# A change to a kernel

A Trainium2 kernel in raw Bass. Each change is traced through the code before it is run; then its result is given, and at the end why.

## The inputs

From the reference program:

~~~python
kernel_name = 'mk_gnn_resnorm_d4_gnn_r32_eda0b3'
~~~

The reference program's inputs, by name, type and shape:

~~~text
x: float32 [3125, 64]
src: int32 [100000]
dst: int32 [100000]
edge_attr_16: float32 [100000, 16]
edge_attr_64: float32 [100000, 64]
edge_attr_9: float32 [100000, 9]
edge_type_64: int32 [100000]
edge_weight1: float32 [100000, 1]
L0_gnn_W_l: float32 [64, 64]
L0_gnn_b_l: float32 [64]
L0_gnn_W_r: float32 [64, 64]
L0_gnn_b_r: float32 [64]
L0_gnn_W_e: float32 [16, 64]
L0_gnn_att: float32 [4, 16]
L0_gnn_bias: float32 [64]
L0_gnn_gamma: float32 [64]
L0_gnn_beta: float32 [64]
L1_gnn_Wq: float32 [64, 128]
L1_gnn_Cqk: float32 [64, 9, 128]
L1_gnn_Cv: float32 [64, 9, 128]
L1_gnn_k_w1: float32 [64, 64]
L1_gnn_k_b1: float32 [64]
L1_gnn_k_w2: float32 [64, 128]
L1_gnn_k_b2: float32 [128]
L1_gnn_v_w1: float32 [64, 64]
L1_gnn_v_b1: float32 [64]
L1_gnn_v_w2: float32 [64, 128]
L1_gnn_v_b2: float32 [128]
L1_gnn_W_out: float32 [128, 64]
L1_gnn_W_self: float32 [64, 64]
L1_gnn_gamma: float32 [64]
L1_gnn_beta: float32 [64]
L2_gnn_Wq: float32 [64, 64]
L2_gnn_bq: float32 [64]
L2_gnn_Wk: float32 [64, 64]
L2_gnn_bk: float32 [64]
L2_gnn_Wv: float32 [64, 64]
L2_gnn_bv: float32 [64]
L2_gnn_Wo: float32 [64, 64]
L2_gnn_bo: float32 [64]
L2_gnn_Wf: float32 [64, 64]
L2_gnn_bf: float32 [64]
L2_gnn_gamma: float32 [64]
L2_gnn_beta: float32 [64]
L3_gnn_basis: float32 [64, 64, 64]
L3_gnn_comp: float32 [64, 64]
L3_gnn_bias: float32 [64]
L3_gnn_res_w: float32 [64, 64]
L3_gnn_res_b: float32 [64]
L3_gnn_gamma: float32 [64]
L3_gnn_beta: float32 [64]
~~~

## The kernel

This version passes the check below. Parts that the changes do not touch are left out, as marked.

~~~python
import concourse.bass as bass
from concourse import mybir
from contextlib import ExitStack
F32 = mybir.dt.float32
I32 = mybir.dt.int32
BF16 = mybir.dt.bfloat16
F32R = mybir.dt.float32r
ALU = mybir.AluOpType
ACT = mybir.ActivationFunctionType
AX = mybir.AxisListType
NODES, EDGES, D = 3125, 100000, 64
P = 128
K = 25
NP = NODES // K
NPAD = P * K
C = 8
J = 784
NCH = J // C
# ... lines 19 to 22 left out
HEADS = [4, 8, 4, 4]
SUMS = [68, 136, 68, 64]
ROW = [s + h for s, h in zip(SUMS, HEADS)]
NEG = -1.0e30
GROUPS = [(k, min(4, K - k)) for k in range(0, K, 4)]
assert NP * K == NODES and NCH % 2 == 0 and EPAD >= EDGES
# ... lines 29 to 39 left out
def graph_kernel(nc, x, dst_shifted, src, ea16t, ea64t, ea9t, etype, ew, w64, we8, cfix, w1, w2, b1, b2, wout, vecs, basis,
# ... lines 41 to 50 left out
    carry_tabs = [dram(f"carry{l}", [NPAD, ROW[l]]) for l in range(4)]
# ... lines 52 to 60 left out
    with top:
# ... lines 62 to 71 left out
        ONES = sb("ONES", [P, P])
# ... lines 73 to 80 left out
        SC = [sb(f"SC{b}", [P, max(ROW), 1 + C]) for b in range(2)]
# ... lines 82 to 87 left out
        def phase_semaphore(name):
            sem = nc.alloc_semaphore(unique(name))
# ... lines 90 to 95 left out
        def over_nodes(v, n=NP):
            return v[0:n, :].unsqueeze(1).to_broadcast([n, K, v.shape[1]])
        class Steps:
            def __init__(self, eng, sem, base=0):
                self.eng, self.sem, self.base, self.n = eng, sem, base, 0
            def do(self, ins):
                ins.then_inc(self.sem, 1)
                self.n += 1
                return ins
            def wait(self, back=0):
                self.eng.wait_ge(self.sem, self.base + (self.n - back))
            def then(self, ins):
                self.do(ins)
                self.wait()
        def chunks(eng, step, peeled=2):
            for t in range(peeled):
                step(t, t // 2, t % 2, t == 0, False)
            with eng.Fori(peeled // 2, NCH // 2 - 1) as n:
                step(n * 2, n, 0, False, False)
                step(n * 2 + 1, n, 1, False, False)
            step(NCH - 2, NCH // 2 - 1, 0, False, False)
            step(NCH - 1, NCH // 2 - 1, 1, False, True)
        def all_chunks(step):
            for t in range(NCH):
                step(t, t // 2, t % 2, t == 0, t == NCH - 1)
        def wait(eng, sem, value):
            if not isinstance(value, int) or value > 0:
                eng.wait_ge(sem, value)
                if eng is nc.sync and not isinstance(value, int):
                    eng.sem_inc(parked, 1)
# ... lines 126 to 135 left out
        def null_carries(sp, l, part):
            k0, k1 = K * part // NULL_PARTS[l], K * (part + 1) // NULL_PARTS[l]
            sp.dma_start(carry_tabs[l].rearrange("(p k) f -> p k f", k=K)[:, k0:k1, :],
                         NULL[:, sum(ROW[:l]):sum(ROW[:l + 1])].unsqueeze(1).to_broadcast([P, k1 - k0, ROW[l]]))\
              .then_inc(carry_nulled[l], 16)
        segments = dst_shifted[0:EPAD].rearrange("(q s) -> q s", s=SEG)
        with ExitStack() as ctx:
# ... lines 143 to 165 left out
            with nc.Block() as block:
                @block.sync
                def _(sp):
# ... lines 169 to 181 left out
                    def blank_spread(pieces):
                        for a in pieces:
                            sp.dma_start(spread.rearrange("(p a m) f -> p a (m f)", a=BLANKS, m=56)[:, a, :]
                                         .rearrange("p (r f) -> p r f", r=4),
                                         ZERO[:, :].unsqueeze(1).to_broadcast([P, 4, 14 * 64]))\
# ... lines 187 to 198 left out
                def _(pool):
                    nc.gpsimd.memset(ONES[:, :], 1.0).then_inc(consts, 1)
# ... lines 201 to 218 left out
                def _(v):
                    st = Steps(v, dve)
# ... lines 221 to 224 left out
                    nc.vector.tensor_tensor(FD[:, :, :], IDENT[:, :].unsqueeze(2).to_broadcast([P, P, 2]),
                                            FIRSTS[:, :].unsqueeze(1).to_broadcast([P, P, 2]), ALU.mult)\
                      .then_inc(diagonal, 1)
                    v.wait_ge(firsts_out, 1)
                    for k0, k1 in SEARCH:
                        ks, n = slice(k0, k1), k1 - k0
                        below = CMP[:, 0:n * SEGS].rearrange("p (k q) -> p k q", q=SEGS)
                        st.then(nc.vector.tensor_tensor(below,
                                                        FB[:, 0:SEGS].unsqueeze(1).to_broadcast([P, n, SEGS]),
                                                        TH[:, ks].unsqueeze(2).to_broadcast([P, n, SEGS]),
# ... lines 235 to 249 left out
                    for part, (k0, k1) in enumerate(PARTS):
                        v.wait_ge(seg_in[part], 16 * (k1 - k0))
                        below = CMP[:, 0:(k1 - k0) * SEG].rearrange("p (k q) -> p k q", q=SEG)
                        st.then(nc.vector.tensor_tensor(below, GS[:, k0:k1, :],
                                                        TH[:, k0:k1].unsqueeze(2).to_broadcast([P, k1 - k0, SEG]),
# ... lines 255 to 277 left out
                def _(pe):
                    pe.wait_ge(diagonal, 1)
                    nc.tensor.matmul(FB[:, 0:SEGS], ONES[:, :], FD[:, :, :].rearrange("p q c -> p (q c)"),
# ... lines 281 to 284 left out
        def project(weights, n_out, biases, tables, keep, spread_at=None, spread_tab=spread, width=64, relations=None):
            per = 512 // n_out
            units = [(k, min(per, K - k)) for k in range(0, K, per)]
            with ExitStack() as ctx:
# ... lines 289 to 306 left out
                with nc.Block() as block:
# ... lines 308 to 336 left out
                    def _(act):
                        for g, (k0, m) in enumerate(GROUPS):
                            act.wait_ge(t_done, g + 1)
                            nc.scalar.activation(XT[:, k0 * P:(k0 + m) * P], PT[g % 2][0:64, 0:m * P], ACT.Copy)\
                              .then_inc(t_copied, 1)
                        if relations is not None:
                            for g in range(8):
                                act.wait_ge(rel_w, g + 1)
                                nc.scalar.activation(whi_all[:, :, 8 * g:8 * g + 8],
                                                     PW[g % 2][:, :].rearrange("i (o r) -> i r o", o=8), ACT.Copy)\
                                  .then_inc(rel_hi, 1)
                    @block.vector
                    def _(v):
                        if doubles:
                            nc.vector.tensor_copy(XD[:, :, :], X[:, :, :].rearrange("p k f -> p (k f)").unsqueeze(2)
                                                  .to_broadcast([P, K * D, 2])).then_inc(doubled, 1)
                        for u, (k0, m) in enumerate(units):
                            v.wait_ge(m_done, u + 1)
                            nc.vector.tensor_tensor(
                                TAB[:, k0:k0 + m, :],
                                PO[u % 4][:, 0:m * n_out].rearrange("p (k n) -> p k n", k=m),
                                biases.unsqueeze(1).to_broadcast([P, m, n_out]), ALU.add).then_inc(m_copied, 1)
# ... lines 359 to 400 left out
        class Relations:
# ... lines 402 to 468 left out
            def high(self, act, g):
                k0, m = GROUPS[g]
                act.wait_ge(self.t_done, g + 1)
                nc.scalar.activation(self.XT2[:, k0 * P:(k0 + m) * P], self.PT[g % 2][:, 0:m * P], ACT.Copy)\
                  .then_inc(self.t_high, 1)
            def keep_turned(self, act, g):
                k0, m = GROUPS[g]
                act.wait_ge(self.t_done, g + 1)
                nc.scalar.activation(self.XT[:, k0 * P:(k0 + m) * P], self.PT[g % 2][0:64, 0:m * P], ACT.Copy)\
# ... lines 478 to 484 left out
            def scalar_copies(self, act, u0, u1):
                for u in range(u0, u1):
# ... lines 487 to 492 left out
                    nc.scalar.activation(self.YS[k % 2][:, g * 512:(g + 1) * 512], self.PO[u % 6][:, :], ACT.Copy)\
# ... lines 494 to 497 left out
            def vector_copies(self, v):
# ... lines 499 to 509 left out
                for r in range(4):
                    m = min(8 * r + 8, K) - 8 * r
                    v.wait_ge(self.res_done, r + 1)
                    nc.vector.tensor_tensor(
                        KEEP[:, 8 * r:8 * r + m, :], self.PT[r % 2][:, 0:m * 64].rearrange("p (k n) -> p k n", k=m),
                        vec("res_b").unsqueeze(1).to_broadcast([P, m, 64]), ALU.add).then_inc(self.res_copied, 1)
# ... lines 516 to 530 left out
        class Edges:
            def __init__(self, ctx, layer, tables, indices):
                self.layer, self.tables, self.indices = layer, tables, indices
                self.H, self.R = HEADS[layer], SUMS[layer]
                self.FE = self.H * CH
                self.weights = self.R > self.FE
# ... lines 537 to 540 left out
                H, R = self.H, self.R
                self.MS = [SC[b][:, R:R + H, :] for b in range(2)]
                self.IDX = {n: self.pair(f"IDX_{n}", [P, C], I32) for n in indices}
                self.G = [self.pair(f"G{g}", [P, C, w]) for g, (_, w, _) in enumerate(tables)]
                if layer == 0:
                    turns = ctx.enter_context(nc.psum_tensor(unique("TURNS"), [P, 1024], F32))
                    rows_of = lambda n: turns[:, 0:n * (1 + C)].rearrange("p (r j) -> p r j", j=1 + C)
                    self.MSG, self.XI = rows_of(R), [rows_of(64)] * 2
                else:
                    self.MSG = (self.wide("MSG", R) if layer > 1 else sb("MSG", [P, R, 1 + C], F32, ctx))
                if layer == 1:
                    decays = ctx.enter_context(nc.psum_tensor(unique("DECAYS"), [P, 1024], F32))
                    self.DEC = [decays[:, 0:112 * (1 + C)].rearrange("p (r j) -> p r j", j=1 + C),
                                sb("DEC_REST", [P, R - 112, 1 + C], F32, ctx)]
                else:
                    self.DEC = self.pair("DEC", [P, R, 1 + C])
                self.OUT = self.pair("OUT", [P, C, R + H])
# ... lines 558 to 568 left out
                self.idx_in, self.attr_in, self.stored = (
                    [self.sem(f"{name}{b}") for b in range(2)] for name in ("idx_in", "attr_in", "stored"))
                self.rows_in = [[self.sem(f"rows{g}_in{b}") for b in range(2)] for g in range(len(tables))]
                self.ready, self.a_steps, self.b_steps = self.sem("ready"), self.sem("a_steps"), self.sem("b_steps")
                self.args_ready, self.exps_ready = self.sem("args_ready"), self.sem("exps_ready")
                self.decays_ready, self.scanned = self.sem("decays_ready"), self.sem("scanned")
                self.max_carried = self.sem("max_carried")
                if layer == 2:
                    self.sent = self.sem("sent")
                self.copied_out, self.weighted = self.sem("copied_out"), self.sem("weighted")
                if layer in (0, 2):
                    self.RAW = self.pair("RAW", [P, C, 64])
                    if layer == 0:
                        self.XE = self.pair("XE", [P, 64, 1 + C])
                    else:
                        self.XI = [self.wide("XI", 64)] * 2
                        rows_and_factors = ctx.enter_context(nc.psum_tensor(unique("XE"), [P, 1024], F32))
                        self.XE = [rows_and_factors[:, 0:64 * (1 + C)].rearrange("p (f j) -> p f j", j=1 + C)] * 2
                        self.EX = [rows_and_factors[:, 640 + 64 * b:704 + 64 * b]
                                   .rearrange("p (a h j) -> p a h j", a=2, h=H) for b in range(2)]
                    self.HOLD = self.pair("HOLD", [P, 64, 1 + C]) if layer == 0 else self.DEC
                    self.FIRST = sb("FIRST", [P, 64], F32, ctx)
# ... lines 591 to 597 stand in the diff
                return [sb(f"{name}{b}", shape, dt, self.ctx) for b in range(2)]
            def wide(self, name, rows):
                two_banks = self.ctx.enter_context(nc.psum_tensor(unique(name), [P, 1024], F32))
                return two_banks[:, 0:rows * (1 + C)].rearrange("p (r j) -> p r j", j=1 + C)
            def bank(self, name):
                return self.ctx.enter_context(nc.psum_tensor(unique(name), [P, 512], F32))
            def constants(self, eng):
                fills = [(SC[1][:, 0:self.R, :], 0.0), (self.MS[1], NEG), (self.BR[:, :, :], NEG)]
# ... lines 606 to 610 left out
                fills += [(self.OUT[b][:, :, self.R:], 0.0) for b in range(2)]
# ... lines 612 to 614 left out
            def first_rows(self, pool, table):
                pool.indirect_dma_start(out=self.FIRST[:, :], out_offset=None, in_=table,
                                        in_offset=bass.IndirectOffsetOnAxis(ap=FIRST_DST[:, 0:1], axis=0))\
                    .then_inc(self.first_in, 16)
# ... lines 619 to 622 left out
            def turn(self, act, t, n, b, first):
                wait(act, self.raw_in[b], (n + 1) * 16)
                if not first:
                    if self.layer == 0:
                        wait(act, self.expanded, t)
# ... lines 628 to 634 stand in the diff
                    nc.scalar.activation(self.XI[b][:, :, 0:1], carry, ACT.Copy)
                nc.scalar.activation(self.XI[b][:, :, 1:1 + C], self.RAW[b][:, :, :].rearrange("p j f -> p f j"),
                                     ACT.Copy).then_inc(self.raw_turned, 1)
                if self.layer == 2:
                    self.same_factors(act, t, b, first)
                else:
                    nc.scalar.activation(self.HOLD[b][:, :, 1:1 + C],
                                         SAME[:, bass.ds(t * C, C)].unsqueeze(1).to_broadcast([P, 64, C]),
# ... lines 643 to 654 stand in the diff
                    wait(v, self.held, t + 1)
                flat = lambda ap: ap.rearrange("p f j -> p (f j)")
                nc.vector.tensor_tensor_scan(flat(self.XE[b][:, :, :]), flat(self.HOLD[b][:, 0:64, :]),
                                             flat(self.XI[b][:, :, :]), 0.0, ALU.mult, ALU.add)\
                    .then_inc(self.expanded, 1)
                wait(v, self.expanded, t + 1)
            def gathers(self, pool):
                def step(t, n, b, first, last):
                    wait(pool, self.idx_in[b], (n + 1) * (16 * len(self.indices)))
                    if not first:
                        if self.layer == 0:
                            wait(pool, self.weighted, t - 1)
                        else:
                            wait(pool, self.scanned, t - 1)
# ... lines 669 to 698 left out
                nc_v.tensor_tensor(self.ARG[:, 0, :, :], self.ARG[:, 0, :, :], self.BR[:, :, 1:1 + C], ALU.add)\
                    .then_inc(self.args_ready, 1)
            def sums(self, v, t, n, b, first, rows, weight=None):
                H, FE, R = self.H, self.FE, self.R
                st = Steps(v, self.b_steps, t * (1 if self.layer == 2 else 2))
                wait(v, self.decays_ready, (t + 1) * self.n_decays())
                if self.layer == 2:
                    wait(v, self.sent, t * 2 + 2)
                if weight is None:
                    w = self.EX[b][:, 1, :, :].unsqueeze(2).to_broadcast([P, H, CH, C])
                    ins = nc.vector.tensor_tensor(
                        self.MSG[:, 0:FE, 1:1 + C].rearrange("p (h c) j -> p h c j", c=CH),
                        rows.rearrange("p j (h c) -> p h c j", c=CH), w, ALU.mult)
                    if self.layer == 0:
                        ins.then_inc(self.weighted, 1)
                    else:
                        st.do(ins)
                    if self.layer == 0:
                        st.do(nc.vector.tensor_copy(self.MSG[:, FE:R, 1:1 + C], self.EX[b][:, 1, :, :]))
                else:
                    st.do(nc.vector.tensor_tensor(self.MSG[:, :, 1:1 + C], rows.rearrange("p j f -> p f j"),
                                                  weight.unsqueeze(1).to_broadcast([P, FE, C]), ALU.mult))
                if self.layer != 2:
                    st.do(nc.vector.tensor_copy(self.MSG[:, :, 0:1], SC[1 - b][:, 0:R, C:C + 1]))
# ... lines 723 to 726 left out
                nc.vector.tensor_tensor_scan(flat(SC[b][:, 0:R, :]), flat(self.DEC[b][:, :, :]),
                                             flat(self.MSG[:, :, :]), 0.0, ALU.mult, ALU.add)\
                    .then_inc(self.scanned, 1)
                wait(v, self.scanned, t + 1)
            def carry_maxima(self, act, t, b):
                nc.scalar.activation(self.LG[:, :, 0:1], self.MS[b][:, :, C:C + 1], ACT.Copy)\
# ... lines 733 to 744 stand in the diff
                    wait(act, self.scanned, t - 1)
                if self.running_max:
                    nc.scalar.activation(self.EX[b][:, :, :, :], self.ARG[:, :, :, :], ACT.Exp)\
                      .then_inc(self.exps_ready, 1)
                    if self.layer == 1:
# ... lines 750 to 752 left out
                    nc.scalar.activation(self.DEC[b][:, 0:FE, 1:1 + C].rearrange("p (h c) j -> p h c j", c=CH),
                                         decay.unsqueeze(2).to_broadcast([P, H, CH, C]), ACT.Copy)\
                      .then_inc(self.decays_ready, 1)
                    nc.scalar.activation(self.DEC[b][:, FE:R, 1:1 + C], decay, ACT.Copy)\
                      .then_inc(self.decays_ready, 1)
                    return
                if self.layer == 2:
                    nc.scalar.activation(self.EX[b][:, 1, :, :], self.ARG[:, 1, :, :], ACT.Exp, scale=1.0 / D ** 0.5)\
                      .then_inc(self.exps_ready, 1)
                    wait(act, self.exps_ready, t + 1)
                    nc.scalar.activation(self.MSG[:, FE:R, 1:1 + C], self.EX[b][:, 1, :, :], ACT.Copy)\
                      .then_inc(self.sent, 1)
                else:
                    self.same_factors(act, t, b, first)
            def same_factors(self, act, t, b, first):
                if not first:
                    wait(act, self.scanned, t - 1)
                act.sem_inc(parked, 1)
                nc.scalar.activation(self.DEC[b][:, :, 1:1 + C],
                                     SAME[:, bass.ds(t * C, C)].unsqueeze(1).to_broadcast([P, self.R, C]),
                                     ACT.Copy)\
                  .then_inc(self.decays_ready, 1)
            def store_rows(self, act, t, n, b, early):
                R, H = self.R, self.H
                wait(act, self.scanned, t + 1)
                if not early:
                    wait(act, self.stored[b], n * 16)
                WD = R + H if self.running_max else R
                nc.scalar.activation(self.OUT[b][:, :, 0:WD], SC[b][:, 0:WD, 1:1 + C].rearrange("p r j -> p j r"),
                                     ACT.Copy).then_inc(self.copied_out, 1)
# ... lines 783 to 785 left out
            def drain_stores(self, act):
                for b in range(2):
                    wait(act, self.stored[b], NCH // 2 * 16)
        def edges_0(src_ap):
            with ExitStack() as ctx:
# ... lines 791 to 811 left out
                with nc.Block() as block:
                    @block.sync
                    def _(sp):
# ... lines 815 to 827 left out
                        def step(t, n, b, first, last):
# ... lines 829 to 848 left out
                            if not isinstance(t, int) or t >= 3:
                                store_weights(t - 3, n - 1 - (1 - b), 1 - b)
                        all_chunks(step)
                        store_weights(NCH - 3, NCH // 2 - 2, 1)
                        for b in range(2):
                            store_weights(NCH - 2 + b, NCH // 2 - 1, b)
                        for b in range(2):
                            wait(sp, wkv_stored[b], NCH // 2 * 16)
                        wait(sp, spread_q_zeroed, NCH * 16)
# ... lines 858 to 906 left out
                    def _(act):
                        wait(act, e.ready, e.N_READY)
                        def breaks(t):
                            nc.scalar.activation(e.BR[:, :, 1:1 + C], BREAK[:, t * C:t * C + C].unsqueeze(1)
                                                 .to_broadcast([P, 4, C]), ACT.Copy).then_inc(broken, 1)
                        breaks(0)
                        def rectify(t, b):
# ... lines 914 to 916 left out
                            nc.scalar.activation(HT[b][:, :, :].rearrange("p a n -> p (a n)"), HID[:, :], ACT.Relu,
                                                 bias=B1[:, 0:1]).then_inc(rectified, 1)
                        def take_weights(t, n, b, half):
# ... lines 920 to 922 left out
                            nc.scalar.activation(WKV[b][:, 4 * half:4 * half + 4, :].rearrange("p c n -> p (c n)"),
                                                 WK[:, :], ACT.Copy).then_inc(wkv_out, 1)
# ... lines 925 to 942 left out
                        take_weights(NCH - 1, NCH // 2 - 1, 1, 1)
                        e.store_rows(act, NCH - 1, NCH // 2 - 1, 1, False)
                        e.drain_stores(act)
                    @block.vector
                    def _(v):
# ... lines 948 to 951 left out
                        nc.vector.tensor_copy(ONER[:, :], ONES[:, :]).then_inc(b2_steps, 1)
                        nc.vector.tensor_scalar(B2R[:, :, :], W2[:, :].unsqueeze(1).to_broadcast([P, 2, 256]), 0.0,
# ... lines 954 to 959 left out
                        def add_own(t, b):
                            wait(v, projected, t + 1)
                            nc.vector.tensor_tensor(T, T, e.XE[b][:, :, 1:1 + C].rearrange("p f j -> p j f"), ALU.add)\
                              .then_inc(own_added, 1)
                        def logits(t, n, b, first):
                            LG = e.LG
                            st = Steps(v, e.a_steps, t * 6)
# ... lines 967 to 971 left out
                            st.then(nc.vector.tensor_tensor(T, T, vec("att").unsqueeze(1).to_broadcast([P, C, 64]),
# ... lines 973 to 993 left out
        def edges_2(src_ap):
            with ExitStack() as ctx:
                e = Edges(ctx, 2, [(kv_tab, 128, "src")], {"src": src_ap})
                N = slice(0, NP)
                SRC = sb("SRC", [P, J], I32, ctx)
                SRC_F = sb("SRC_F", [P, NCH], F32, ctx)
                NODE, NODE_F = sb("NODE", [P, K], I32, ctx), sb("NODE_F", [P, K], F32, ctx)
                KV = sb("KV", [P, K, 128], F32, ctx)
                HOT = sb("HOT", [P, K, P], F32, ctx)
                SPREAD, PICK = e.bank("SPREAD"), e.bank("PICK")
# ... lines 1004 to 1011 stand in the diff
                        sp.dma_start(SRC[:, :], src_ap).then_inc(src_in, 16)
                        def step(t, n, b, first, last):
                            e.load_indices(sp, t, n, b, first)
                            e.load_spread(sp, t, n, b, first)
# ... lines 1016 to 1025 left out
                    def _(pe):
                        wait(pe, cast, 2)
                        wait(pe, kv_in, 16)
                        def spread_sources(t):
                            wait(pe, hot[1], t)
                            nc.tensor.matmul(SPREAD[:, 0:P], SRC_F[:, t:t + 1].to_broadcast([P, P]), IDENT[:, :],
                                             start=True, stop=True).then_inc(src_spread, 1)
# ... lines 1033 to 1038 stand in the diff
                                                       stop=False)
                            ins.then_inc(low_read, 1)
                            wait(pe, hot[1], t + 1)
                            if not last:
                                spread_sources(t + 1)
                            for k in range(13, K):
                                ins = nc.tensor.matmul(PICK[:, 0:128], HOT[N, k, :], KV[N, k, :], start=False,
                                                       stop=(k == K - 1))
                            ins.then_inc(picked, 1)
                        all_chunks(step)
# ... lines 1049 to 1054 stand in the diff
                            nc.scalar.activation(e.G[0][b][:, C - 1, :], PICK[:, 0:128], ACT.Copy).then_inc(placed, 1)
# ... lines 1056 to 1062 stand in the diff
                                place(t + 1, 1 - b)
                            e.store_rows(act, t, n, b, first)
                        all_chunks(step)
                        e.drain_stores(act)
                    @block.vector
                    def _(v):
                        e.constants(nc.vector)
                        wait(v, numbered, 1)
                        nc.vector.tensor_copy(NODE_F[:, :], NODE[:, :]).then_inc(cast, 1)
                        wait(v, src_in, 16)
                        nc.vector.tensor_copy(SRC_F[:, :], SRC[:, :].rearrange("p (t c) -> p t c", c=C)[:, :, C - 1])\
                          .then_inc(cast, 1)
                        wait(v, cast, 2)
                        wait(v, e.ready, e.N_READY)
                        def compare(t, half):
                            ks = HALVES[half]
                            m = ks.stop - ks.start
                            if half == 0:
                                wait(v, src_spread, t + 1)
                                wait(v, low_read, t)
                            else:
                                wait(v, picked, t)
                            nc.vector.tensor_tensor(HOT[N, ks, :], SPREAD[N, 0:P].unsqueeze(1).to_broadcast([NP, m, P]),
                                                    NODE_F[N, ks].unsqueeze(2).to_broadcast([NP, m, P]), ALU.is_equal)\
                              .then_inc(hot[half], 1)
                        compare(0, 0)
                        compare(0, 1)
                        def scores(t, n, b, first):
                            st = Steps(v, e.a_steps, t * 2)
                            wait(v, e.rows_in[0][b], (n + 1) * (16 * e.gathered))
                            wait(v, placed, t + 1)
                            st.then(nc.vector.tensor_tensor(e.T1[:, :, :], e.G[0][b][:, :, 0:64],
                                                            e.XE[b][:, :, 1:1 + C].rearrange("p f j -> p j f"),
# ... lines 1096 to 1103 left out
                        def step(t, n, b, first, last):
                            e.expand(v, t, n, b, first)
                            more = not isinstance(t, int) or t + 2 < NCH
# ... lines 1107 to 1154 left out
        def edges_1(src_ap):
            with ExitStack() as ctx:
# ... lines 1157 to 1170 left out
                high, low, split, sent = e.sem("high"), e.sem("low"), e.sem("split"), e.sem("sent")
# ... lines 1172 to 1183 left out
                with nc.Block() as block:
# ... lines 1185 to 1212 left out
                    def _(pool):
# ... lines 1214 to 1221 left out
                        def messages(t, n, b):
                            wait(pool, e.exps_ready, t + 1)
                            wait(pool, col_used, t * 2 + 2)
                            wait(pool, e.scanned, t)
                            wait(pool, rest_scanned, t)
                            if t < NCH - 2:
                                wait(pool, e.args_ready, t + 2)
                            nc.gpsimd.tensor_tensor(
                                e.MSG[:, 0:128, 1:1 + C].rearrange("p (h c) j -> p h c j", c=CH),
                                RW[b][:, :, 128:256].rearrange("p j (h c) -> p h c j", c=CH),
                                e.EX[b][:, 1, :, :].unsqueeze(2).to_broadcast([P, 8, CH, C]), ALU.mult)\
# ... lines 1233 to 1247 left out
                        low_part(NCH - 1, 1)
                        for t in range(NCH - 4, NCH):
                            messages(t, t // 2, t % 2)
                    @block.tensor
                    def _(pe):
# ... lines 1253 to 1263 left out
                        def column(t, b, c, first):
# ... lines 1265 to 1269 left out
                            edges_ = slice(c * P, (c + 1) * P)
# ... lines 1271 to 1289 left out
                    def _(act):
                        def flags(t):
                            wait(act, q_expanded, t - 1)
                            nc.scalar.activation(SAME_HERE[t % 2][:, :], SAME[:, t * C:t * C + C], ACT.Copy)\
                              .then_inc(flagged, 1)
                        def split_last(t, b):
                            wait(act, made, t * 2 + 1)
                            wait(act, col_done, t * 2 - 2)
                            nc.scalar.activation(X4[b][:, :], LAST[:, :], ACT.Copy, scale=ODD[:, 0:1]).then_inc(high, 1)
                            wait(act, low, t + 1)
                            nc.scalar.activation(X4[b][:, :], LAST[:, :], ACT.Copy).then_inc(split, 1)
                        def send_weights(t, b):
                            nc.scalar.activation(e.MSG[:, :, 0:1], SC[1 - b][:, 0:136, C:C + 1], ACT.Copy)\
                              .then_inc(sent, 1)
                            nc.scalar.activation(e.MSG[:, 128:136, 1:1 + C], e.EX[b][:, 1, :, :], ACT.Copy)\
                              .then_inc(sent, 1)
                        def decays(t, b):
                            wait(act, e.exps_ready, t + 1)
                            wait(act, e.scanned, t)
                            decay = e.EX[b][:, 0, :, :]
                            nc.scalar.activation(e.DEC[0][:, :, 1:1 + C].rearrange("p (h c) j -> p h c j", c=CH),
                                                 decay[:, 0:7, :].unsqueeze(2).to_broadcast([P, 7, CH, C]), ACT.Copy)\
                              .then_inc(e.decays_ready, 1)
                            nc.scalar.activation(e.DEC[1][:, 0:CH, 1:1 + C],
                                                 decay[:, 7:8, :].to_broadcast([P, CH, C]), ACT.Copy)\
                              .then_inc(e.decays_ready, 1)
                            nc.scalar.activation(e.DEC[1][:, CH:CH + 8, 1:1 + C], decay, ACT.Copy)\
# ... lines 1317 to 1320 left out
                        nc.scalar.activation(CF_HI[:, :], CF_LAST, ACT.Copy).then_inc(cf_hi, 1)
# ... lines 1322 to 1324 left out
                        def step(t, n, b, first, last):
                            if not first:
                                e.factors(act, t - 1, before(n, b), 1 - b, isinstance(t, int) and t == 1)
                                e.carry_maxima(act, t - 1, 1 - b)
                            nc.scalar.activation(e.BR[:, :, 1:1 + C], BREAK[:, t * C:t * C + C].unsqueeze(1)
                                                 .to_broadcast([P, 8, C]), ACT.Copy).then_inc(broken, 1)
                            if t + 2 < NCH:
# ... lines 1332 to 1341 left out
                        e.factors(act, NCH - 1, NCH // 2 - 1, 1, False)
                        wait(act, rest_scanned, NCH - 1)
                        decays(NCH - 1, 1)
                        send_weights(NCH - 1, 1)
                        e.store_rows(act, NCH - 2, NCH // 2 - 1, 0, False)
                        wait(act, rest_scanned, NCH)
                        e.store_rows(act, NCH - 1, NCH // 2 - 1, 1, False)
                        e.drain_stores(act)
                    @block.vector
                    def _(v):
# ... lines 1352 to 1358 left out
                        def outer_last(t):
                            if not isinstance(t, int) or t > 0:
# ... lines 1361 to 1366 left out
                        def outer(n, b):
                            wait(v, sh_in[b], (n + 1) * 32)
                            nc.vector.tensor_tensor(XF[b][:, 0:4, :], XT[:, :].unsqueeze(1).to_broadcast([P, 4, C * P]),
                                                    SHB[b][:, 0:4, :], ALU.mult).then_inc(made, 1)
                        def product(t, n, b, which):
                            if which == 0:
                                wait(v, asked, t + 1)
                                if not isinstance(t, int) or t >= 2:
                                    wait(v, weighted, t - 1)
                            four = slice(4 * which, 4 * which + 4)
# ... lines 1377 to 1380 left out
                        def row_step(t, n, b, j):
                            if j == 0:
                                wait(v, q_in[b], (n + 1) * 16)
                                wait(v, flagged, t + 1)
                                if isinstance(t, int) and t == 0:
# ... lines 1386 to 1431 left out
                        def sums(t, n, b, first, beside):
                            wait(v, e.decays_ready, t * 3 + 3)
                            wait(v, e.scanned, t)
                            wait(v, sent, t * 2 + 2)
# ... lines 1436 to 1439 left out
                            nc.vector.tensor_tensor_scan(flat(SC[b][:, 112:136, :]), flat(e.DEC[1][:, :, :]),
                                                         flat(e.MSG[:, 112:136, :]), 0.0, ALU.mult, ALU.add)\
                              .then_inc(rest_scanned, 1)
                            beside(6)
                            nc.vector.tensor_tensor_scan(flat(SC[b][:, 0:112, :]), flat(e.DEC[0]),
                                                         flat(e.MSG[:, 0:112, :]), 0.0, ALU.mult, ALU.add)\
                              .then_inc(e.scanned, 1)
                        def step(t, n, b, first, last):
# ... lines 1448 to 1458 left out
                            else:
                                product(t - 1, before(n, b), 1 - b, 1)
                                row(0)
                                logits(t - 1, before(n, b), 1 - b, isinstance(t, int) and t == 1, row)
# ... lines 1463 to 1468 left out
                            if not isinstance(t, int) or t >= 2:
                                sums(t - 2, n - 1, b, isinstance(t, int) and t == 2, row)
# ... lines 1471 to 1476 left out
                        end = NCH - 1
                        product(end, NCH // 2 - 1, 1, 1)
                        logits(end, NCH // 2 - 1, 1, False, lambda j: None)
                        sums(end - 1, NCH // 2 - 1, 0, False, lambda j: None)
                        sums(end, NCH // 2 - 1, 1, False, lambda j: None)
        def finish_layer(layer, relation_weights=None):
            H, R, WD = HEADS[layer], SUMS[layer], ROW[layer]
            FE = H * CH
            has_weights = R > FE
# ... lines 1486 to 1488 left out
            with ExitStack() as ctx:
# ... lines 1490 to 1532 left out
                N = slice(0, NP)
# ... lines 1534 to 1538 left out
                with nc.Block() as block:
# ... lines 1540 to 1575 left out
                    def _(pe):
# ... lines 1577 to 1586 left out
                        def column_sums(g):
                            k0, m = MERGES[g]
                            pe.wait_ge(y_ready, g + 1)
                            for k in range(k0, k0 + m):
                                last = nc.tensor.matmul(PB[:, 0:64], ONES[N, :], Y[N, k, :], start=(k == 0),
# ... lines 1592 to 1594 left out
                        def first_mean():
                            pe.wait_ge(y_ready, 1)
                            for k in range(4):
                                last = nc.tensor.matmul(CP[0][:, 0:64], ONES[N, :], Y[N, k, :], start=(k == 0),
                                                        stop=(k == 3))
                            last.then_inc(bn_first, 1)
                        def shifted_sums(g):
                            k0, m = MERGES[g]
                            pe.wait_ge(shifted, g + 1)
                            for k in range(k0, k0 + m):
                                last = nc.tensor.matmul(PB[:, 0:64], ONES[N, :], Y[N, k, :], start=(k == 0),
# ... lines 1606 to 1609 left out
                            for a in range(k0, k0 + m, 4):
                                b = min(a + 4, k0 + m)
                                last = nc.tensor.matmul(PV[:, 0:(b - a) * 64], ONES[N, :],
# ... lines 1613 to 1644 left out
                        if layer == 1:
                            column_sums(LAST)
                            for part, (k0, k1) in enumerate(BN_PARTS):
                                pe.wait_ge(squared, part + 1)
                                last = nc.tensor.matmul(PV[:, 0:(k1 - k0) * 64], ONES[N, :],
# ... lines 1650 to 1655 left out
                    def _(act):
# ... lines 1657 to 1672 left out
                        def layer_norm(turn, k0, k1):
                            for i, (a, b) in enumerate(halves(k0, k1)):
                                act.wait_ge(ln_out, 2 * turn + i + 1)
                                nc.scalar.activation(SQ2[N, a:b, :], SQ[N, a:b, :], ACT.Square).then_inc(ln_sq, 1)
                            act.wait_ge(ln_var, turn + 1)
                            nc.scalar.activation(SN[N, 2, k0:k1], SN[N, 2, k0:k1], ACT.Sqrt).then_inc(ln_sd, 1)
                        def squares(g):
                            k0, m = MERGES[g]
                            act.wait_ge(shifted, g + 1)
                            nc.scalar.activation(SQ[N, k0:k0 + m, :], Y[N, k0:k0 + m, :], ACT.Square).then_inc(squared, 1)
# ... lines 1683 to 1707 left out
                        if layer == 1:
                            for part, (a, b) in enumerate(BN_PARTS):
                                act.wait_ge(centred, part + 1)
                                nc.scalar.activation(SQ[N, a:b, :], Y[N, a:b, :], ACT.Square).then_inc(squared, 1)
# ... lines 1712 to 1723 left out
                    def _(v):
# ... lines 1725 to 1778 left out
                        def arguments(g):
# ... lines 1780 to 1783 left out
                            tt(GC[N, ks, R:WD], GC[N, ks, R:WD], MX[N, ks, :], ALU.subtract).then_inc(merge_arg, 1)
# ... lines 1785 to 2028 left out
~~~

## The check

Each version is built for the chip and then run in the instruction-level simulator with its race detector on. The run must end, and the outputs must be finite and agree with the reference within bounds. A version can fail by a data race, a semaphore race, a deadlock, NaN or inf, wrong values, a read of memory that it has not written, or a refusal by the build. The simulator fills memory that was never written with NaN and refuses most reads of bytes that still belong to an earlier tile.

## Change 1, to the kernel above

~~~diff
--- before.py
+++ after.py
@@ -591,7 +591,7 @@
                     self.raw_in = [self.sem(f"raw_in{b}") for b in range(2)]
                     self.raw_turned, self.held, self.expanded = (self.sem("raw_turned"), self.sem("held"),
                                                                  self.sem("expanded"))
-                    self.x_steps, self.first_in = self.sem("x_steps"), self.sem("first_in")
+                    self.first_in = self.sem("first_in")
             def sem(self, name):
                 return phase_semaphore(name)
             def pair(self, name, shape, dt=F32):
@@ -628,7 +628,7 @@
                         wait(act, self.scanned, t - 1)
                     else:
                         wait(act, self.expanded, t)
-                if self.layer == 0:
+                if self.layer in (0, 2):
                     if first:
                         wait(act, self.first_in, 16)
                     carry = self.FIRST[:, :].unsqueeze(2) if first else self.XE[1 - b][:, :, C:C + 1]
@@ -643,12 +643,6 @@
                                          ACT.Copy).then_inc(self.held, 1)
             def expand(self, v, t, n, b, first):
                 wait(v, self.raw_turned, t + 1)
-                if self.layer == 2:
-                    st = Steps(v, self.x_steps, t)
-                    if first:
-                        wait(v, self.first_in, 16)
-                    before_ = self.FIRST[:, :].unsqueeze(2) if first else self.XE[1 - b][:, :, C:C + 1]
-                    st.then(nc.vector.tensor_copy(self.XI[b][:, :, 0:1], before_))
                 if self.layer == 2:
                     wait(v, self.decays_ready, t + 1)
                 else:
@@ -733,12 +727,12 @@
                   .then_inc(self.max_carried, 1)
             def n_decays(self):
                 return 2 if self.running_max else 1
+            def carried_rows(self, act, t, b):
+                wait(act, self.scanned, t)
+                nc.scalar.activation(self.MSG[:, :, 0:1], SC[1 - b][:, 0:self.R, C:C + 1], ACT.Copy)\
+                  .then_inc(self.sent, 1)
             def factors(self, act, t, n, b, first):
                 H, FE, R = self.H, self.FE, self.R
-                if self.layer == 2:
-                    wait(act, self.scanned, t)
-                    nc.scalar.activation(self.MSG[:, :, 0:1], SC[1 - b][:, 0:R, C:C + 1], ACT.Copy)\
-                      .then_inc(self.sent, 1)
                 if self.layer != 3:
                     wait(act, self.args_ready, t + 1)
                 if not first:
@@ -1004,8 +998,9 @@
                 src_in, kv_in, numbered, cast = e.sem("src_in"), e.sem("kv_in"), e.sem("numbered"), e.sem("cast")
                 src_spread, picked, placed = e.sem("src_spread"), e.sem("picked"), e.sem("placed")
                 hot = [e.sem("hot_low"), e.sem("hot_high")]
-                low_read = e.sem("low_read")
-                HALVES = (slice(0, 13), slice(13, K))
+                low_read, squares, hot_rows = e.sem("low_read"), e.sem("squares"), e.sem("hot_rows")
+                ROWS = 4
+                HALVES = (slice(ROWS, 13), slice(13, K))
                 with nc.Block() as block:
                     @block.sync
                     def _(sp):
@@ -1033,6 +1028,7 @@
                         spread_sources(0)
                         def step(t, n, b, first, last):
                             wait(pe, hot[0], t + 1)
+                            wait(pe, hot_rows, t + 1)
                             wait(pe, placed, t)
                             for k in range(0, 13):
                                 ins = nc.tensor.matmul(PICK[:, 0:128], HOT[N, k, :], KV[N, k, :], start=(k == 0),
@@ -1049,6 +1045,16 @@
                     @block.scalar
                     def _(act):
                         wait(act, e.ready, e.N_READY)
+                        wait(act, cast, 2)
+                        def compare_rows(t):
+                            wait(act, src_spread, t + 1)
+                            wait(act, low_read, t)
+                            for k in range(ROWS):
+                                nc.scalar.activation(HOT[N, k, :], SPREAD[N, 0:P], ACT.Square, bias=NODE_F[N, k:k + 1],
+                                                     scale=-1.0).then_inc(squares, 1)
+                            wait(act, squares, (t + 1) * ROWS)
+                            nc.scalar.activation(HOT[N, 0:ROWS, :], HOT[N, 0:ROWS, :], ACT.Relu, bias=ONES[N, 0:1],
+                                                 scale=-2.0).then_inc(hot_rows, 1)
                         def place(t, b):
                             wait(act, picked, t + 1)
                             wait(act, e.scanned, t - 1)
@@ -1056,7 +1062,12 @@
                         def step(t, n, b, first, last):
                             if first:
                                 e.turn(act, t, n, b, True)
+                                compare_rows(0)
+                                compare_rows(1)
                                 place(0, 0)
+                            e.carried_rows(act, t, b)
+                            if not isinstance(t, int) or t + 2 < NCH:
+                                compare_rows(t + 2)
                             e.factors(act, t, n, b, first)
                             if not last:
                                 e.turn(act, t + 1, n + b, 1 - b, False)
~~~

### Trace

1. The hunks in order.
   - Edges init: `x_steps` goes, `first_in` stays.
   - `turn`: the carry copy into column 0 of `XI` now runs on ScalarE for layers 0 and 2. It touches FIRST, XE and XI.
   - `expand`: the VectorE carry copy goes, with its `first_in` wait and its `x_steps` self-wait.
   - `factors`: the copy into `MSG[:, :, 0:1]` moves to `carried_rows`, still counted in `sent`.
   - edges_2 semaphores: `squares` and `hot_rows` are new, `ROWS = 4`, and the low half becomes slice(4, 13).
   - PE: a wait on `hot_rows` at t + 1 is added.
   - ScalarE prologue: a wait on `cast` at 2, and `compare_rows`, which reads SPREAD, NODE_F and ONES and writes HOT[N, 0:4].
   - ScalarE step: `compare_rows(0)` and `compare_rows(1)` at the start, then `carried_rows(t)` and `compare_rows(t + 2)` before `factors`.

2. Removed `x_steps`: do users remain? The one printed use was inside the deleted `expand` block, which was guarded by layer 2. Layer 0 never entered it.

3. Carry in `turn`, layer 2. XE is one buffer used for both b, and XI likewise.
   - Trip 0: `wait(act, self.first_in, 16)`, then FIRST goes to column 0. The second activation fills columns 1 to 8 and increments `raw_turned` to 1. `expand(0)` waits on 1.
   - Trip 1: the else branch runs `wait(act, self.expanded, t)`, so `expanded` >= 1. Scan 0 is then complete, so XE column C is written and XI has been read.
   - Last trip, 97: `expanded` >= 97 means scans 0 to 96 are done.
   Does `raw_turned` cover the unsignalled column copy? Both are ScalarE instructions, and the Trainium skill's TensorE text calls that queue strict FIFO. The two writes touch disjoint columns, the first is issued earlier, and the increment sits on the completion of the later one. The column copy reads XE or FIRST, which no preceding ScalarE instruction writes. The scan that overwrites XE starts only after `raw_turned` reaches t + 1, so the write-after-read is closed too.

4. Waits lost from VectorE. `first_in` protected FIRST, which only the moved copy reads. The `x_steps` wait protected column 0 before the scan, and `raw_turned` now does that. The scan still waits on `decays_ready` at t + 1, and `scores` reads XE only after `wait(v, self.expanded, t + 1)`.

5. `carried_rows`. Trip 0: `scanned` >= 0, and SC[1] was zeroed by `constants`, covered by `e.ready`. Trip 1: `scanned` >= 1, so scan 0 has filled SC[0] and finished reading MSG. The increments per trip remain two: column 0, then rows FE:R. `sums` waits on `t * 2 + 2`, giving 2, 4, up to 196. No increment is lost or doubled, and both come from ScalarE in unchanged relative order.

6. HOT values. Square with scale -1 and bias NODE_F gives (node - source)^2. Relu with scale -2 and bias 1 gives 1 for zero distance. Any integer distance of at least 1 gives 1 - 2 = -1 or lower, clamped to 0. Equality matches `ALU.is_equal` exactly, and a large sentinel also clamps to 0. The k-th bias is `NODE_F[N, k:k + 1]`, shape [125, 1], matching HOT[N, k, :] of [125, 128]. The biases lie in SBUF and the input in PSUM, which ScalarE may read. HOT is F32 in SBUF.

7. First-read checks. NODE_F: ScalarE waits `cast` at 2, after both casts. SPREAD: `src_spread` at t + 1. ONES: filled by GpSimd in an earlier block; `first_mean` and the first block's matmul are other readers. The in-place Relu reads four squared rows after `wait(act, squares, (t + 1) * ROWS)`: 4, 8, up to 392. Four increments per call make those counts exact.

8. HOT reuse. Before the squares of trip t, `low_read` >= t, which marks the end of PE matmuls k = 0 to 12 of trip t - 1. For trip 1 that is 1. PE trip t reads rows 0 to 3 after `hot_rows` >= t + 1 and rows 4 to 12 after `hot[0]` >= t + 1. The halves 0:4, 4:13 and 13:25 cover all 25 rows without overlap.

9. SPREAD reuse. PE issues `spread_sources(t + 1)` inside step t, after `wait(pe, hot_rows, t + 1)` at its top and `wait(pe, hot[1], t + 1)` in the helper. The ScalarE squares finish before the Relu that increments `hot_rows`, so both readers are done before the write.

10. Can the start deadlock? `compare_rows(0)` needs `src_spread` 1, which PE gives unconditionally after its input waits. `compare_rows(1)` needs `low_read` 1 and `src_spread` 2. PE step 0 needs `hot[0]` 1, `hot_rows` 1 and `placed` 0. The next spread needs `hot[1]` 1, given by the prologue `compare(0, 1)`. Then `place(0, 0)` follows on `picked` 1. Nothing there waits on `placed` 1 or on a score.

11. The steady state. ScalarE step t issues `compare_rows(t + 2)` ahead of `factors(t)`. It needs `low_read` t + 2 and `src_spread` t + 3 from PE step t + 1. That step needs `hot_rows` t + 2 and `placed` t + 1, both from earlier ScalarE work, plus VectorE's `compare(t + 1, 0)` and `compare(t + 1, 1)`. If VectorE issued those only after a wait on `exps_ready` or `sent` of trip t, the engines would lock. Their placement falls in lines 1107 to 1154, left out. The printed `more = ... t + 2 < NCH` matches comparisons for t + 2 made in step t, which puts those for t + 1 earlier. At t = 96 and 97 the call is skipped, so the total is 98 on every side.

12. Bank sharing. At t = 0, `compare_rows(t)` and VectorE's `compare(t, half)` can read SPREAD at the same moment; nothing orders them. The new XE carry read in `turn(t + 1)` can also meet VectorE's EX read in `sums(t)`, since XE reaches element 575 and EX starts at 640, both in the second bank. The Trainium skill's PSUM page says read against read on one bank and quadrant collides on silicon. Would the check count it? It is a simulator race detector, and reads change no bytes. Whether its bank rule includes pairs of reads is not shown, so this remains the main open risk.

13. XE carry read against a write: `factors(t)` waited on `args_ready` t + 1. The next VectorE write to those banks is `expand(t + 1)`, held by `raw_turned`. ScalarE's own EX writes are on the same queue. No write meets the read.

14. Weighing: every byte-level hazard closes. Two doubts remain: concurrent PSUM reads, and the hidden position of the comparisons. The riskiest new access is ScalarE's read of SPREAD against the next PE write, closed by `wait(pe, hot_rows, t + 1)`. The forecast is a pass, with a bank-conflict race as the leading alternative.

Verdict before the run: it passes the check (chance of passing: 73 in 100).

### Result

The version failed with a data race.

~~~text
PsumBankConflict: PSUM bank conflict (core 0): Activation READ(SPREAD) and the earlier DVE READ(SPREAD) both use PSUM bank 6, partitions 0-31, and nothing orders them: the earlier instruction is DVE instruction #3748 and engine Activation is only synchronized with DVE instructions through #3746.
Prior Instruction I-20821 : DVE TensorTensor out=[dt.float32@HOT_set+1664:[[3200, 125], [1, 1536]]] in=[dt.float32@SPREAD_set:[[512, 125], [0, 12], [1, 128]], dt.float32@NODE_F_set+13:[[25, 125], [1, 12], [0, 128]]] op=AluOpType.is_equal  update:S[hot_high]++1
Current Instruction I-17879 : ACT Activation wait:S[src_spread]>=1 out=[dt.float32@HOT_set:[[3200, 125], [1, 128]]] in=[dt.float32@SPREAD_set:[[512, 125], [1, 128]], dt.float32@NODE_F_set:[[25, 125], [1, 1]], -1, 0] func=ActivationFunctionType.Square  update:S[squares]++1
~~~

## Trying a fix

Step 12 found it: Activation's first square reads SPREAD (bank 6) unordered against DVE #3748, `compare(0, 1)`; synchronization reaches only #3746. `compare` must wait for `squares`. Its second pair needs order too: `sums` must wait for the next `turn`'s carry read through `raw_turned`, avoiding a cycle.

~~~diff
--- before.py
+++ after.py
@@ -699,4 +699,5 @@
                 if self.layer == 2:
                     wait(v, self.sent, t * 2 + 2)
+                    wait(v, self.raw_turned, min(t + 2, NCH))
                 if weight is None:
                     w = self.EX[b][:, 1, :, :].unsqueeze(2).to_broadcast([P, H, CH, C])
@@ -1087,4 +1088,5 @@
                         wait(v, e.ready, e.N_READY)
                         def compare(t, half):
+                            wait(v, squares, (t + 1) * ROWS)
                             ks = HALVES[half]
                             m = ks.stop - ks.start
~~~

Four squares per trip precede both comparisons, and PE still waits for both readers. The next carry read follows `sent` and needs only `expanded` and earlier scans, so `sums` can wait for it; `min` caps the last count at 98. The main risk is a deadlock if left-out lines compare trip t + 2 before the scan that `carried_rows(t)` needs. Another unordered bank pair could also appear. Chance of passing: 77 in 100.

The patched version passed the check.

The run confirms that the patched version passes, simulator only and not on a chip. Both hunks cure by real order, but no run tested either alone. "needs only `expanded` and earlier scans" leaves out `raw_in`, on which `turn` also waits. The second hunk orders more than the pair needs: `sums` also waits for the eight-column copy. A semaphore on the carry copy itself would be narrower and would not rest on the later copy's increment.

## Why change 1 failed

Before the change only VectorE read SPREAD, so its queue kept the two comparisons apart, and the carry copy out of XE was VectorE's as well.

The deciding rule is in both the message and the Trainium skill's PSUM page: two engines on one bank and quadrant collide, reads against reads included. On trn2 that raises `PSUM_COLLISION`, and colliding readers mostly get wrong data, so on a chip the result could be wrong wherever the two reads overlap in time (this kernel was not run there).

The trace in hindsight. Step 12 found the cause, kept it only as an open risk, and the trace still forecast a pass. It wrote "nothing orders them" and cited the collision rule, then argued that "reads change no bytes" and that the checker's bank rule "is not shown". The skill page includes ScalarE read with VectorE read among the collisions, so nothing printed supported discounting a pair of reads.

Step 14 then ranked byte hazards first and weighed an unordered pair, certain at t = 0, as a doubt. It called ScalarE's read of SPREAD against the next PE write the riskiest new access, but that pair was ordered; the unordered partner was VectorE's read.

Step 12's second pair also follows from the printed arithmetic: element 575 and EX's start at 640 both lie past 512. No message named that pair. The patched version orders it, but no run shows what the first hunk alone would have given.

Step 3 inferred from strict FIFO that the later activation's increment covers the earlier one's completion. The patched version still relies on it, in `expand` and now also in `sums`, since both wait on `raw_turned` and the carry copy has no increment of its own.

To carry over. When an access to a PSUM tensor moves to or is added on a second engine, look for a wait, or a chain of waits, that orders it against every access by another engine to the same bank and quadrant, reads included, and count the bank from element offsets when two tensors share an allocation.
